# A change to a kernel

A Trainium2 kernel in Tile for eight cores. Each change is traced through the code before it is run; then its result is given, and at the end why.

## The inputs

From the reference program:

~~~python
kernel_name = 'mk_hybrid_d1_jaxref_r8_6f90a3'
~~~

The reference program's inputs, by name, type and shape, before any split over the cores:

~~~text
L0_attn_a_x: bfloat16 [4, 1024, 128]
L0_attn_a_w_attn: bfloat16 [256, 128]
L0_attn_a_b_attn: bfloat16 [256]
L0_attn_a_w_k2: bfloat16 [128, 128]
L0_attn_a_b_k2: bfloat16 [128]
L0_attn_a_w_proj: bfloat16 [128, 128]
L0_attn_a_b_proj: bfloat16 [128]
L0_attn_b_W_in: bfloat16 [128, 512]
L0_attn_b_conv_w: bfloat16 [256, 1, 4]
L0_attn_b_conv_b: bfloat16 [256]
L0_attn_b_W_x: bfloat16 [256, 96]
L0_attn_b_W_dt: bfloat16 [64, 256]
L0_attn_b_b_dt: bfloat16 [256]
L0_attn_b_A_log: bfloat16 [256, 16]
L0_attn_b_D: bfloat16 [256]
L0_attn_b_W_out: bfloat16 [256, 128]
L0_ffn_sw1: bfloat16 [128, 256]
L0_ffn_sw2: bfloat16 [128, 256]
L0_ffn_sw3: bfloat16 [256, 128]
L0_ffn_ew1: bfloat16 [8, 128, 256]
L0_ffn_ew2: bfloat16 [8, 128, 256]
L0_ffn_ew3: bfloat16 [8, 256, 128]
L0_ffn_rw: bfloat16 [128, 8]
L0_ffn_rb: bfloat16 [8]
~~~

## The kernel

This version passes the check below. Parts that the changes do not touch are left out, as marked.

~~~python
import contextlib
import numpy as np
from concourse import mybir, bass
from concourse.libnrt import PhysicalAddress
from concourse.kernels.custom_comms.operand import DstId, remote_transfer
from concourse.kernels.custom_comms.subchip_allgather import plan
# ... lines 7 to 13 stand in the diff
SC = 8.0 ** -0.5
def input_shard_spec():
    return {
        "L0_attn_a_x": (("core_a", "core_b"), None, None),
        "L0_attn_a_w_k2": ("hbm", None),
        "L0_attn_a_b_k2": ("hbm",),
        "L0_attn_b_W_dt": (None, "hbm"),
        "L0_attn_b_b_dt": ("hbm",),
        "L0_attn_b_A_log": ("hbm", None),
        "L0_attn_b_D": ("hbm",),
    }
class K:
    pass
def kernel(tc, ins, outs):
    nc = tc.nc
    V, S, G, PE = nc.vector, nc.scalar, nc.gpsimd, nc.tensor
    i_ = lambda n: ins["L0_" + n]
    k = K()
    with contextlib.ExitStack() as st:
        P = st.enter_context(tc.sbuf_pool(name="sb", bufs=1))
        PS = st.enter_context(tc.psum_pool(name="ps", bufs=1))
        DR = st.enter_context(tc.tile_pool(name="dr", bufs=1, space=bass.MemoryType.DRAM))
        def sb(name, shape, dt=HF, bufs=1):
# ... lines 37 to 53 stand in the diff
                k.table = "exp"
        def silu_table():
# ... lines 56 to 66 stand in the diff
        def send(slot, src_of, dst_of):
            for arm in tc.SwitchCoreId([mybir.EngineType.Pool], n=128):
                me = plan(2, 0)[arm.pa.phys]
                tr = []
                for d, w in enumerate(me.writes):
                    pa = PhysicalAddress.from_phys(w.dst)
                    tr.append(remote_transfer(
                        dst_ids=[DstId(rid=pa.rid, pnc=pa.pnc)], dma_engine_mask=w.engines,
                        remote_sem=cc.sems[slot].sem, src=src_of(d), dst=dst_of(me.rank)))
                cc.remote_dma_fused(tr)
        pid = nc.sync.partition_id()
# ... lines 78 to 80 left out
        ra = pida % 2
        nra = 1 - ra
        table = np.zeros((128, 128 + 128 + 128 + 8 + 256 + 9), np.float32)
        ii = np.arange(128)
        table[:, 0:128] = np.eye(128)
        for a in range(128):
            for b in range(128):
                if a // 32 == b // 32 and a % 32 < 8 and b % 32 < 8:
                    table[a, 128 + b] = 1.0
                if a < b:
                    table[a, 256 + b] = 1.0
        table[:, 384:392] = np.arange(8)[None]
        for f in range(64):
            h, i = f // 8, f % 8
            table[f, 392 + (h // 4) * 128 + 32 * (h % 4) + i] = 1.0
        table[8::32, 648] = 1.0
        for f in range(64):
            table[f, 649 + f // 8] = 1.0
# ... lines 99 to 102 left out
        tabd = nc.inline_tensor(table, name="tabd")
        vsd = nc.inline_tensor(vs, name="vsd")
        xt = sb("xt", [128, 8, D], BF)
        xv = i_("attn_a_x")[0, :, :].rearrange("(n p) d -> p n d", p=128)
        nc.sync.dma_start(out=xt[:, 0:4, :], in_=xv[:, 0:4, :])
        tab = sb("tab", [128, 657], F32)
        nc.scalar.dma_start(out=tab[:], in_=tabd[:, :])
        wnat = sb("wnat", [64, 3, D], BF)
        wa = i_("attn_a_w_attn")
        nc.sync.dma_start(out=wnat[:, 0, :], in_=wa[bass.ds(r * 64, 64), :])
        nc.sync.dma_start(out=wnat[:, 1, :], in_=wa[bass.ds(r * 64 + 128, 64), :])
        nc.scalar.dma_start(out=wnat[:, 2, :], in_=i_("attn_a_w_k2")[:, :])
        bnat = sb("bnat", [64, 3], BF)
        ba = i_("attn_a_b_attn").rearrange("(a b) -> a b", b=1)
        nc.sync.dma_start(out=bnat[:, 0:1], in_=ba[bass.ds(r * 64, 64), :])
        nc.sync.dma_start(out=bnat[:, 1:2], in_=ba[bass.ds(r * 64 + 128, 64), :])
        nc.scalar.dma_start(out=bnat[:, 2:3], in_=i_("attn_a_b_k2").rearrange("(a b) -> a b", b=1)[:, :])
# ... lines 120 to 128 stand in the diff
        nc.sync.dma_start(out=bpr[:], in_=i_("attn_a_b_proj").rearrange("(a b) -> a b", a=1)[:, :])
        w1 = sb("w1", [128, 9, 256], BF)
        w2 = sb("w2", [128, 9, 256], BF)
        w3 = sb("w3", [128, 9, 2, D], BF)
        rw = sb("rw", [128, 8], BF)
        rb = sb("rb", [1, 8], BF)
        nc.sync.dma_start(out=rw[:], in_=i_("ffn_rw")[:, :])
        nc.sync.dma_start(out=rb[:], in_=i_("ffn_rb").rearrange("(a b) -> a b", a=1)[:, :])
        nc.sync.dma_start(out=w1[:, 8, :], in_=i_("ffn_sw1")[:, :])
        nc.sync.dma_start(out=w2[:, 8, :], in_=i_("ffn_sw2")[:, :])
        nc.sync.dma_start(out=w3[:, 8], in_=i_("ffn_sw3")[:, :].rearrange("(a p) d -> p a d", p=128))
        nc.sync.dma_start(out=w1[:, 0:8, :], in_=i_("ffn_ew1")[:, :, :].rearrange("e p h -> p e h"))
        nc.sync.dma_start(out=w2[:, 0:8, :], in_=i_("ffn_ew2")[:, :, :].rearrange("e p h -> p e h"))
        for a in range(2):
            nc.sync.dma_start(out=w3[:, 0:8, a, :], in_=i_("ffn_ew3")[:, a * 128:(a + 1) * 128, :].rearrange("e p d -> p e d"))
        winx = sb("winx", [128, 2, D], BF)
        winz = sb("winz", [128, D], BF)
        cwb = sb("cwb", [128, 2, D, 4], BF)
        cb = sb("cb", [128, 2], BF)
        wx = sb("wx", [128, 2, 96], BF)
        wdt = sb("wdt", [64, D], BF)
        bdt = sb("bdt", [1, D], BF)
        alog = sb("alog", [128, 16], BF)
        dcol = sb("dcol", [128, 1], BF)
        wo = sb("wo", [128, 2, D], BF)
# ... lines 154 to 156 left out
        for o, rr in enumerate((r, nr)):
            nc.sync.dma_start(out=winx[:, o, :], in_=win[:, bass.ds(rr * 128, 128)])
            nc.sync.dma_start(out=cwb[:, o], in_=cw[:, bass.ds(rr * 128, 128), :].to_broadcast([128, 128, 4]))
            nc.sync.dma_start(out=cb[:, o:o + 1], in_=cbd[bass.ds(rr * 128, 128), :])
            nc.sync.dma_start(out=wx[:, o, :], in_=i_("attn_b_W_x")[bass.ds(rr * 128, 128), :])
        nc.sync.dma_start(out=winz[:], in_=win[:, bass.ds(r * 128 + 256, 128)])
        nc.sync.dma_start(out=wdt[:], in_=i_("attn_b_W_dt")[:, :])
        nc.sync.dma_start(out=bdt[:], in_=i_("attn_b_b_dt").rearrange("(a b) -> a b", a=1)[:, :])
        nc.sync.dma_start(out=alog[:], in_=i_("attn_b_A_log")[:, :])
        nc.sync.dma_start(out=dcol[:], in_=i_("attn_b_D").rearrange("(a b) -> a b", b=1)[:, :])
        nc.sync.dma_start(out=wo[:], in_=i_("attn_b_W_out")[:, :].rearrange("(a p) d -> p a d", p=128))
        idf = tab[:, 0:128]
        blockm = tab[:, 128:256]
        strict = tab[:, 256:384]
        row8 = tab[:, 648:649]
        headsel = tab[0:64, 649:657]
        iota8 = tab[:, 384:392]
        idb = sb("idb", [128, 128], BF)
        idh = sb("idh", [128, 128])
        selb = sb("selb", [64, 256], BF)
        vselh = sb("vselh", [128, 64])
        ones = sb("ones", [1, 512])
        G.memset(ones[:], 1.0)
        nhalf = sb("nhalf", [128, 8], F32)
        G.memset(nhalf[:], -0.5)
        V.tensor_copy(idh[:], idf)
        V.tensor_copy(idb[:], idf)
# ... lines 184 to 190 stand in the diff
            for t in range(n):
                V.bn_stats(stt[:, t, :], xin[:, t, :])
                V.bn_aggr(mv[:, t, :], stt[:, t, :])
            G.tensor_scalar(ve[:, 0:n], mv[:, 0:n, 1], 1e-5, None, op0=O.add)
            G.tensor_tensor(ve[:, 0:n], ve[:, 0:n], nhalf[:, 0:n], op=O.pow)
# ... lines 196 to 207 stand in the diff
        V.tensor_scalar(bcol[:, :, 1], bcol[:, :, 1], row8, None, op0=O.add)
        bt = sb("bt", [128, 2], F32)
        V.tensor_scalar(bt[:], bcol[:, :, 2], 0.01 * SC, None, op0=O.mult)
        xn = sb("xn", [128, 8, D])
        xnT = sb("xnT", [128, T + 1])
        qT = sb("qT", [128, 2, T])
        kT = sb("kT", [128, 2, T])
        qaT = sb("qaT", [128, 2, T])
        kaT = sb("kaT", [128, 2, T])
        katok = sb("katok", [128, 8, 256])
        vaug = sb("vaug", [128, 8, 8, 32])
        vsh = sb("vsh", [128, 8, 64])
        yar = sb("yar", [128, 8, 8, 32])
        eau = sb("eau", [128, 8, 8, 32])
# ... lines 222 to 258 stand in the diff
            n = len(ts)
# ... lines 260 to 266 stand in the diff
                V.tensor_copy(katok[:, 4 * hf:4 * hf + 4, g * 128:(g + 1) * 128], ps[:, 0:512].rearrange("p (t f) -> p t f", t=4))
        class Attn:
# ... lines 269 to 280 stand in the diff
                self.i += 1
                off, segs = 0, []
                for kb, dq in pk:
                    segs.append((kb, dq, off, L - 128 * dq))
# ... lines 285 to 291 stand in the diff
                            j = 2 * jp + jj
                            rows = slice(32 * j, 32 * j + 9)
                            PE.matmul(s_[:, jj, o:o + w], lhsT=kT[rows, g, kb * 128:kb * 128 + 128],
                                      rhs=qT[rows, g, c * L + 128 * dq:c * L + L], start=True, stop=True, tile_position=(32 * j, 0))
                    S.activation(pt[:, :, 0:off], s_[:, :, 0:off], A.Exp, scale=SC)
                    for kb, dq, o, w in segs:
                        if kb >= self.kb0:
                            G.affine_select(out=pt[:, :, o:o + 128], in_=pt[:, :, o:o + 128], pattern=[[0, 2], [1, 128]],
                                            compare_op=O.is_ge, fill=0.0, base=0, channel_multiplier=-1)
                    pts.append(pt)
# ... lines 302 to 317 stand in the diff
                    if self.i < len(self.work):
# ... lines 319 to 371 stand in the diff
                        if k.S is not None:
                            PE.matmul(so, lhsT=idh[:], rhs=k.S[:, g, :], start=False, stop=(g == 1))
# ... lines 374 to 380 stand in the diff
                    for j in range(4):
# ... lines 382 to 487 stand in the diff
        dd = sb("dd", [128, 128])
        dcf = sb("dcf", [128, 1], F32)
        k.h = None
        def late_consts():
# ... lines 492 to 498 stand in the diff
            bpr2 = sb("bpr2", [1, D], F32)
            G.tensor_scalar(bpr2[:], bpr[:], 2.0, None, op0=O.mult)
            G.tensor_copy(bprh[:], bpr2[:])
            G.memset(xm[0][:, 0:3], 0.0)
            S.activation(na[:], alog[:], A.Exp)
            G.tensor_scalar(na[:], na[:], -1.0, None, op0=O.mult)
            for o in range(2):
                for q in range(4):
                    G.tensor_tensor(wk[:, o, q, :], winx[:, o, :], cwb[:, o, :, q], op=O.mult)
            G.tensor_copy(cbf[:], cb[:])
# ... lines 509 to 668 stand in the diff
~~~

## The check

Each version is built for the chip and then run in the instruction-level simulator with its race detector on. The run must end, and the outputs must be finite and agree with the reference within bounds. A version can fail by a data race, a semaphore race, a deadlock, NaN or inf, wrong values, a read of memory that it has not written, or a refusal by the build. The simulator fills memory that was never written with NaN and refuses most reads of bytes that still belong to an earlier tile. Tile gives a tile its slot at its first write; tiles of one tag take their slots in the order in which the code first writes them, while other ready work may be reordered; a deadlock over slots is found when the kernel is built.

## Change 1, to the kernel above

~~~diff
--- before.py
+++ after.py
@@ -7,7 +7,7 @@
 A = mybir.ActivationFunctionType
 O = mybir.AluOpType
 BF, HF, F32, U32 = mybir.dt.bfloat16, mybir.dt.float16, mybir.dt.float32, mybir.dt.uint32
-T, D, NCH = 1024, 128, 2
+T, D, NCH = 1024, 128, 4
 L = T // NCH
 LO = L // 2
 NT, NO = L // 128, LO // 128
@@ -37,17 +37,8 @@
             return P.tile(shape, dt, tag=name, name=name, bufs=bufs)
         def pt_(tag, bufs, shape=None, dt=F32):
             return PS.tile(shape or [128, 512], dt, tag=tag, name=tag, bufs=bufs)
-        def sc():
-            return pt_("sc", 2, [128, 2, 512])
-        def pv():
-            return pt_("pv", 1)
-        def ab(c, dt=F32):
-            if c:
-                return pt_("sc", 2, [128, 2, 512] if dt == F32 else [128, 2, 1024], dt)[:, 0, :]
+        def ab(dt=F32):
             return pt_("ab", 2, [128, 512] if dt == F32 else [128, 1024], dt)
-        mm = ab
-        def acc(c):
-            return pv() if c else pt_("acc", 1)
         def exp_table():
             if k.table != "exp":
                 S.preload_act_table_set("natural_log_exp_and_others")
@@ -56,11 +47,11 @@
             if k.table != "silu":
                 S.preload_act_table_set("silu_and_others")
                 k.table = "silu"
-        k.table = None
+        k.table = "exp"
         yfull = [sb(f"yfull{c}", [128, 2, 2, LO]) for c in range(NCH)]
         xm = [sb(f"xm{c}", [128, 3 + L]) for c in range(NCH)]
         yrec = [sb(f"yrec{c}", [128, 2, LO]) for c in range(NCH)]
-        every = [sb(f"every{c}", [128, 8, NO * D], BF) for c in range(NCH)]
+        every = [sb(f"every{c}", [128, 8, D], BF) for c in range(NCH)]
         cc = st.enter_context(tc.collective(
             replica_groups=[list(range(8))],
             shared_outs=[t[:] for t in yfull + xm + yrec + every], sems=4 * NCH))
@@ -120,9 +111,9 @@
         vsel32 = sb("vsel32", [128, 64], F32)
         nc.scalar.dma_start(out=vsel32[:], in_=vsd[bass.ds(ra * 128, 128), :])
         nc.sync.dma_start(out=xt[:, 4:8, :], in_=xv[:, 4:8, :])
-        xo = sb("xo", [128, NCH, NO, D], BF)
+        xo = sb("xo", [128, NCH, D], BF)
         for c in range(NCH):
-            nc.scalar.dma_start(out=xo[:, c], in_=i_("attn_a_x")[0, bass.ds(ra * LO + c * L, LO), :].rearrange("(n p) d -> p n d", p=128))
+            nc.scalar.dma_start(out=xo[:, c], in_=i_("attn_a_x")[0, bass.ds(ra * LO + c * L, LO), :])
         wpn = sb("wpn", [128, D], BF)
         nc.sync.dma_start(out=wpn[:], in_=i_("attn_a_w_proj")[:, :])
         bpr = sb("bpr", [1, D], BF)
@@ -184,7 +175,7 @@
         V.tensor_copy(selb[:], tab[0:64, 392:648])
         V.tensor_copy(vselh[:], vsel32[:])
         S.preload_act_table_set("exp_and_others")
-        def layernorm(xin, n, xout, name):
+        def layernorm(xin, n, xout):
             stt = sb("stt", [128, 8, 6], F32, 2)
             mv = sb("mv", [128, 8, 2], F32, 2)
             ve = sb("ve", [128, 8], F32, 2)
@@ -196,12 +187,13 @@
             for t in range(n):
                 V.tensor_scalar(xout[:, t, :], xin[:, t, :], mv[:, t, 0:1], ve[:, t:t + 1], op0=O.subtract, op1=O.mult)
         wpad = sb("wpad", [128, 3, 256], BF)
+        ps = pt_("sc", 2, [128, 2, 512])
         for m in range(3):
-            ps = ab(0)
-            PE.matmul(ps[:, 0:256], lhsT=wnat[:, m, :], rhs=selb[:], start=True, stop=True)
-            S.copy(wpad[:, m, :], ps[:, 0:256])
+            PE.matmul(ps[:, m // 2, (m % 2) * 256:(m % 2) * 256 + 256], lhsT=wnat[:, m, :], rhs=selb[:], start=True, stop=True)
+        S.copy(wpad[:, 0:2, :].rearrange("p a b -> p (a b)"), ps[:, 0, :])
+        S.copy(wpad[:, 2, :], ps[:, 1, 0:256])
         bcol = sb("bcol", [128, 2, 3], F32)
-        ps = mm(0)
+        ps = ab()
         for g in range(2):
             PE.matmul(ps[:, 3 * g:3 * g + 3], lhsT=selb[:, g * 128:(g + 1) * 128], rhs=bnat[:], start=(g == 0), stop=(g == 1))
         V.tensor_copy(bcol[:], ps[:, 0:6].rearrange("p (g m) -> p g m", g=2))
@@ -222,37 +214,37 @@
         k.S = None
         def xnorm(hf):
             tl = slice(4 * hf, 4 * hf + 4)
-            layernorm(xt[:, tl], 4, xn[:, tl], "a")
-            ps = mm(hf, HF)
+            layernorm(xt[:, tl], 4, xn[:, tl])
+            ps = ab(HF)
             for t in range(4):
                 PE.transpose(ps[:, t * 128:(t + 1) * 128], xn[:, 4 * hf + t, :], idh[:])
             V.tensor_copy(xnT[:, hf * 512:(hf + 1) * 512], ps[:, 0:512])
         def qkv(hf):
             cs = slice(hf * 512, hf * 512 + 512)
-            ps = mm(0)
+            for g in range(2):
+                gs = slice(g * 128, g * 128 + 128)
+                p1 = ab()
+                PE.matmul(p1[:], lhsT=wpad[:, 0, gs], rhs=xnT[:, cs], start=True, stop=True)
+                V.tensor_scalar(qT[:, g, cs], p1[:], bcol[:, g, 0:1], None, op0=O.add)
+                p1 = ab()
+                PE.matmul(p1[:], lhsT=wpad[:, 1, gs], rhs=xnT[:, cs], start=True, stop=True)
+                S.activation(kT[:, g, cs], p1[:], A.Identity, bias=bcol[:, g, 1:2])
+        def vproj(hf):
+            ps = ab()
             for t in range(4):
                 PE.matmul(ps[:, t * 64:(t + 1) * 64], lhsT=xnT[:, hf * 512 + t * 128:hf * 512 + t * 128 + 128], rhs=vselh[:], start=(t == 0), stop=(t == 3))
-            for g in range(2):
-                gs = slice(g * 128, g * 128 + 128)
-                p1 = ab(0)
-                PE.matmul(p1[:], lhsT=wpad[:, 0, gs], rhs=xnT[:, cs], start=True, stop=True)
-                V.tensor_scalar(qT[:, g, cs], p1[:], bcol[:, g, 0:1], None, op0=O.add)
-                p1 = ab(0)
-                PE.matmul(p1[:], lhsT=wpad[:, 1, gs], rhs=xnT[:, cs], start=True, stop=True)
-                S.activation(kT[:, g, cs], p1[:], A.Identity, bias=bcol[:, g, 1:2])
-                if g == 0:
-                    V.tensor_copy(vaug[:, 4 * hf:4 * hf + 4, :, 0:8], ps[:, 0:256].rearrange("p (t h i) -> p t h i", t=4, h=8))
+            V.tensor_copy(vaug[:, 4 * hf:4 * hf + 4, :, 0:8], ps[:, 0:256].rearrange("p (t h i) -> p t h i", t=4, h=8))
         def qkv2(hf):
             cs = slice(hf * 512, hf * 512 + 512)
             for g in range(2):
                 gs = slice(g * 128, g * 128 + 128)
                 V.scalar_tensor_tensor(qaT[:, g, cs], qT[:, g, cs], 0.02, qT[:, g, cs], op0=O.mult, op1=O.min)
-                p2 = ab(0)
+                p2 = ab()
                 PE.matmul(p2[:], lhsT=wpad[:, 2, gs], rhs=xnT[:, cs], start=True, stop=True)
                 S.activation(kaT[:, g, cs], p2[:], A.Tanh, bias=bt[:, g:g + 1], scale=0.01 * SC)
                 V.tensor_scalar(kaT[:, g, cs], kaT[:, g, cs], 0.5 * SC, 0.5 * SC, op0=O.mult, op1=O.add)
         def vshift(ts):
-            ps = mm(0)
+            ps = ab()
             for t in ts:
                 o = t * 128 + 1
                 PE.matmul(ps[:, (t - ts[0]) * 64:(t - ts[0] + 1) * 64], lhsT=xnT[:, o:o + 128], rhs=vselh[:], start=(t == ts[0]), stop=(t == ts[-1]))
@@ -260,7 +252,7 @@
             V.tensor_copy(vsh[:, ts[0]:ts[0] + n, :], ps[:, 0:n * 64].rearrange("p (t f) -> p t f", t=n))
         def katoks(hf):
             for g in range(2):
-                ps = mm(0, HF)
+                ps = ab(HF)
                 for t in range(4):
                     o = hf * 512 + t * 128
                     PE.transpose(ps[:, t * 128:(t + 1) * 128], kaT[:, g, o:o + 128], idh[:])
@@ -269,12 +261,11 @@
             def __init__(self, c):
                 self.c, self.kb0 = c, c * NT
                 kb0 = self.kb0
-                packs = [[(kb, 0)] for kb in range(kb0)] + [[(kb0, 0)], [(kb0 + 1, 1), (kb0 + 3, 3)], [(kb0 + 2, 2)]]
+                packs = [[(2 * i, 0), (2 * i + 1, 0)] for i in range(c)] + [[(kb0, 0), (kb0 + 1, 1)]]
                 self.work = [(g, pk) for g in range(2) for pk in packs]
                 self.i = 0
                 self.pend = []
-                self.y = [None, None]
-                self.done = [False, False]
+                self.y = None
             def score(self):
                 c = self.c
                 g, pk = self.work[self.i]
@@ -285,7 +276,7 @@
                     off += L - 128 * dq
                 pts = []
                 for jp in range(2):
-                    s_ = sc()
+                    s_ = pt_("sc", 2, [128, 2, 512])
                     pt = sb("pt", [128, 2, 512], BF, 6)
                     for kb, dq, o, w in segs:
                         for jj in range(2):
@@ -302,16 +293,12 @@
                 self.pend.append((g, pts, segs))
             def pvmm(self):
                 g, pts, segs = self.pend.pop(0)
-                first = self.y[g] is None
-                if first:
-                    self.y[g] = pv()
+                if self.y is None:
+                    self.y = pt_("pv", 1)
                 for kb, dq, o, w in segs:
                     for j in range(4):
-                        PE.matmul(self.y[g][32 * j:32 * j + 32, 128 * dq:512], lhsT=vaug[:, kb, 4 * g + j, :], rhs=pts[j // 2][:, j % 2, o:o + w],
-                                  start=first, stop=(kb == self.kb0 + 2), tile_position=(0, 32 * j))
-                    first = False
-                if segs[0][0] == self.kb0 + 2:
-                    self.finish(g)
+                        PE.matmul(self.y[32 * j:32 * j + 32, g * L + 128 * dq:g * L + L], lhsT=vaug[:, kb, 4 * g + j, :], rhs=pts[j // 2][:, j % 2, o:o + w],
+                                  start=(kb == 0), stop=(kb == self.kb0 + 1), tile_position=(0, 32 * j))
             def step(self, n=1):
                 exp_table()
                 for _ in range(n):
@@ -319,53 +306,49 @@
                         self.score()
                         if len(self.pend) > 1:
                             self.pvmm()
-                    elif self.pend:
-                        self.pvmm()
-            def finish(self, g):
+            def finish(self):
+                while self.i < len(self.work):
+                    self.step()
+                while self.pend:
+                    self.pvmm()
                 kb0 = self.kb0
                 ysb = sb("ysb", [128, 512], F32, 2)
-                V.tensor_copy(ysb[:], self.y[g][:])
-                ytp = mm(self.c)
-                for t in range(NT):
-                    PE.transpose(ytp[:, t * 128:(t + 1) * 128], ysb[:, t * 128:(t + 1) * 128], idf)
-                rec = sb("rec", [128, NT, 4], F32, 2)
-                yt4 = ytp[:].rearrange("p (t j i) -> p t j i", t=NT, j=4)
+                V.tensor_copy(ysb[:], self.y[:])
+                ytp = ab()
+                for g in range(2):
+                    for t in range(NT):
+                        PE.transpose(ytp[:, (t * 2 + g) * 128:(t * 2 + g + 1) * 128], ysb[:, g * L + t * 128:g * L + (t + 1) * 128], idf)
+                rec = sb("rec", [128, NT, 8], F32, 2)
+                yt4 = ytp[:].rearrange("p (t h i) -> p t h i", t=NT, h=8)
                 V.reciprocal(rec[:], yt4[:, :, :, 8])
                 tsl = slice(kb0, kb0 + NT)
-                for t in range(NT):
-                    V.tensor_tensor(yar[:, kb0 + t, 4 * g:4 * g + 4, 0:8], yt4[:, t, :, 0:8], rec[:, t, :].unsqueeze(2).to_broadcast([128, 4, 8]), op=O.mult)
-                V.tensor_tensor(eau[:, tsl, 4 * g:4 * g + 4, 0:8], vsh[:, tsl].rearrange("p t (h i) -> p t h i", h=8)[:, :, 4 * g:4 * g + 4],
-                                yar[:, tsl, 4 * g:4 * g + 4, 0:8], op=O.subtract)
-        def ma_scores(c, tp):
+                V.tensor_tensor(yar[:, tsl, :, 0:8], yt4[:, :, :, 0:8], rec[:].unsqueeze(3).to_broadcast([128, NT, 8, 8]), op=O.mult)
+                V.tensor_tensor(eau[:, tsl, :, 0:8], vsh[:, tsl].rearrange("p t (h i) -> p t h i", h=8), yar[:, tsl, :, 0:8], op=O.subtract)
+        def ma_scores(c):
             ma = sb("ma", [128, 4, 4, 128], HF, 2)
             for jp in range(2):
-                s_ = [ab(0), ab(0)] if c == 0 else None
-                if c:
-                    s2 = sc()
-                    s_ = [s2[:, 0, :], s2[:, 1, :]]
+                s_ = pt_("sc", 2, [128, 2, 512])
                 for tt in range(2):
-                    t = c * NT + 2 * tp + tt
+                    t = c * NT + tt
                     ts = slice(t * 128, t * 128 + 128)
                     for g in range(2):
                         for jj in range(2):
                             j = 2 * jp + jj
                             rows = slice(32 * j, 32 * j + 8)
-                            PE.matmul(s_[jj][:, tt * 256 + g * 128:tt * 256 + g * 128 + 128], lhsT=kaT[rows, g, ts], rhs=qaT[rows, g, ts],
+                            PE.matmul(s_[:, jj, tt * 256 + g * 128:tt * 256 + g * 128 + 128], lhsT=kaT[rows, g, ts], rhs=qaT[rows, g, ts],
                                       start=True, stop=True, tile_position=(32 * j, 0))
-                if c:
-                    V.tensor_tensor(ma[:, 2 * jp:2 * jp + 2].rearrange("p j a q -> p (j a) q"), s2[:].rearrange("p j (a q) -> p (j a) q", q=128), strict.unsqueeze(1).to_broadcast([128, 8, 128]), op=O.mult)
-                else:
-                    for jj in range(2):
-                        V.tensor_tensor(ma[:, 2 * jp + jj], s_[jj][:].rearrange("p (a q) -> p a q", q=128), strict.unsqueeze(1).to_broadcast([128, 4, 128]), op=O.mult)
+                V.tensor_tensor(ma[:, 2 * jp:2 * jp + 2].rearrange("p j a q -> p (j a) q"), s_[:].rearrange("p j (a q) -> p (j a) q", q=128),
+                                strict.unsqueeze(1).to_broadcast([128, 8, 128]), op=O.mult)
             return ma
-        def ma_out(c, tp, ma, ysend):
-            yT = pv()
+        def ma_out(c, ma):
+            ysend = sb("ysend", [128, 2, 2, LO], HF, 2)
+            yT = pt_("pv", 1)
             for tt in range(2):
-                t = c * NT + 2 * tp + tt
+                t = c * NT + tt
                 ts = slice(t * 128, t * 128 + 128)
                 sn = None
                 if t < 7:
-                    sp = mm(c)
+                    sp = ab()
                     for g in range(2):
                         so = sp[:, g * 128:g * 128 + 128]
                         PE.matmul(so, lhsT=katok[:, t, g * 128:g * 128 + 128], rhs=eau[:, t, 4 * g:4 * g + 4, :].rearrange("p j i -> p (j i)"), start=(g == 0), stop=(g == 1 and k.S is None))
@@ -374,7 +357,7 @@
                     sn = sb("Sst", [128, 2, 128], HF, 3)
                     V.tensor_tensor(sn[:], sp[:, 0:256].rearrange("p (g f) -> p g f", g=2), blockm.unsqueeze(1).to_broadcast([128, 2, 128]), op=O.mult)
                 for g in range(2):
-                    yo = yT[:, g * 256 + tt * 128:g * 256 + tt * 128 + 128]
+                    yo = yT[:, tt * 256 + g * 128:tt * 256 + g * 128 + 128]
                     PE.matmul(yo, lhsT=yar[:, t, 4 * g:4 * g + 4, :].rearrange("p j i -> p (j i)"), rhs=idh[:], start=(tt == 0 and g == 0), stop=False)
                     if k.S is not None:
                         PE.matmul(yo, lhsT=k.S[:, g, :], rhs=qaT[:, g, ts], start=False, stop=False)
@@ -382,106 +365,98 @@
                         PE.matmul(yo[32 * j:32 * j + 32], lhsT=eau[:, t, 4 * g + j, :], rhs=ma[:, j, tt * 2 + g, :], start=False, stop=(tt == 1 and g == 1), tile_position=(0, 32 * j))
                 if sn is not None:
                     k.S = sn
-            half, pos = (2 * tp) // NO, (2 * tp) % NO
-            V.tensor_copy(ysend[:, half, :, pos * 128:pos * 128 + 256], yT[:].rearrange("p (g t) -> p g t", g=2))
-        def ma_all(c, mid=None):
-            ysend = sb("ysend", [128, 2, 2, LO], HF, 2)
-            for tp in range(NT // 2):
-                ma_out(c, tp, ma_scores(c, tp), ysend)
-                if mid:
-                    mid()
+            V.tensor_copy(ysend[:].rearrange("p a g t -> p (a g t)"), yT[:])
+            return ysend
+        def e1(c, ysend):
             send(c, lambda d: ysend[:, d], lambda s: yfull[c][:, s])
-        x1 = [sb(f"x1_{c}", [128, NO, D], F32) for c in range(NCH)]
-        x2 = [sb(f"x2_{c}", [128, NO, D], F32) for c in range(NCH)]
-        x3 = [sb(f"x3_{c}", [128, NO, D], F32) for c in range(NCH)]
+        x1 = [sb(f"x1_{c}", [128, D], F32) for c in range(NCH)]
+        x2 = [sb(f"x2_{c}", [128, D], F32) for c in range(NCH)]
+        x3 = [sb(f"x3_{c}", [128, D], F32) for c in range(NCH)]
+        x4 = [sb(f"x4_{c}", [128, D], BF) for c in range(NCH)]
         wpp = sb("wpp", [128, 4, 128], BF)
         bprh = sb("bprh", [1, D], BF)
         def proj(c):
-            cc.wait_inc(cc.sems[c], 16, acquire=[yfull[c][:]])
-            ps = mm(c)
-            for t in range(NO):
-                o = ps[:, t * 128:(t + 1) * 128]
-                PE.matmul(o, lhsT=ones[:, 0:128], rhs=bprh[:], start=(t == 0), stop=False)
-                for s in range(2):
-                    for g in range(2):
-                        PE.matmul(o, lhsT=yfull[c][:, s, g, t * 128:(t + 1) * 128], rhs=wpp[:, 2 * s + g, :], start=False, stop=(t == NO - 1 and s == 1 and g == 1))
-            V.tensor_tensor(x1[c][:].rearrange("p t d -> p (t d)"), ps[:, 0:LO], xo[:, c].rearrange("p t d -> p (t d)"), op=O.add)
-        def ffn_head(c, xin):
+            cc.wait_inc(cc.sems[c], 16, acquire=[yfull[c][:]], expected_ns=2500)
+            ps = ab()
+            PE.matmul(ps[:, 0:128], lhsT=ones[:, 0:128], rhs=bprh[:], start=True, stop=False)
+            for s in range(2):
+                for g in range(2):
+                    PE.matmul(ps[:, 0:128], lhsT=yfull[c][:, s, g, :], rhs=wpp[:, 2 * s + g, :], start=False, stop=(s == 1 and g == 1))
+            V.tensor_tensor(x1[c][:], ps[:, 0:128], xo[:, c], op=O.add)
+        def normT(xin, name):
+            xf = sb("xf", [128, 1, D], HF, 2)
+            layernorm(xin[:].unsqueeze(1), 1, xf)
+            ps = ab(HF)
+            PE.transpose(ps[:, 0:128], xf[:, 0, :], idh[:])
+            xT = sb(name, [128, LO], HF, 2)
+            V.tensor_copy(xT[:], ps[:, 0:128])
+            return xT
+        def ffn_head(xin):
             f = K()
-            f.c, f.xin = c, xin
-            xf = sb("xf", [128, NO, D], HF, 2)
-            layernorm(xin, NO, xf, "f")
-            ps = mm(c, HF)
-            for t in range(NO):
-                PE.transpose(ps[:, t * 128:(t + 1) * 128], xf[:, t, :], idh[:])
-            xT = f.xT = sb("xT", [128, LO], HF, 2)
-            V.tensor_copy(xT[:], ps[:, 0:LO])
-            lg = mm(c)
-            for t in range(NO):
-                o = lg[:, t * 8:t * 8 + 8]
-                PE.matmul(o, lhsT=xT[:, t * 128:(t + 1) * 128], rhs=rw[:], start=(t == 0), stop=False)
-                PE.matmul(o, lhsT=ones[:, 0:128], rhs=rb[:], start=False, stop=(t == NO - 1))
-            lgs = sb("lgs", [128, NO, 8], F32, 2)
-            mx = sb("mx", [128, NO, 8], F32, 2)
-            mi = sb("mi", [128, NO, 8], U32, 2)
-            mf = sb("mf", [128, NO, 2], F32, 2)
-            gd = sb("gd", [128, NO], F32, 2)
-            gw = sb("gw", [128, NO, 2], F32, 2)
-            g1 = sb("g1", [128, NO, 8], F32, 2)
-            g2 = sb("g2", [128, NO, 8], F32, 2)
-            gt = f.gt = sb("gt", [128, NO, 8], HF, 2)
-            V.tensor_copy(lgs[:], lg[:, 0:NO * 8].rearrange("p (t e) -> p t e", t=NO))
-            for t in range(NO):
-                V.max(mx[:, t, :], lgs[:, t, :])
-                V.max_index(mi[:, t, :], mx[:, t, :], lgs[:, t, :])
-            V.tensor_copy(mf[:], mi[:, :, 0:2])
-            V.tensor_tensor(gd[:], mx[:, :, 0], mx[:, :, 1], op=O.subtract)
+            f.xin = xin
+            xT = f.xT = normT(xin, "xT")
+            lg = ab()
+            PE.matmul(lg[:, 0:8], lhsT=xT[:], rhs=rw[:], start=True, stop=False)
+            PE.matmul(lg[:, 0:8], lhsT=ones[:, 0:128], rhs=rb[:], start=False, stop=True)
+            lgs = sb("lgs", [128, 8], F32, 2)
+            mx = sb("mx", [128, 8], F32, 2)
+            mi = sb("mi", [128, 8], U32, 2)
+            mf = sb("mf", [128, 2], F32, 2)
+            gd = sb("gd", [128, 1], F32, 2)
+            gw = sb("gw", [128, 2], F32, 2)
+            g1 = sb("g1", [128, 8], F32, 2)
+            g2 = sb("g2", [128, 8], F32, 2)
+            gt = f.gt = sb("gt", [128, 8], HF, 2)
+            V.tensor_copy(lgs[:], lg[:, 0:8])
+            V.max(mx[:], lgs[:])
+            V.max_index(mi[:], mx[:], lgs[:])
+            V.tensor_copy(mf[:], mi[:, 0:2])
+            V.tensor_tensor(gd[:], mx[:, 0:1], mx[:, 1:2], op=O.subtract)
             silu_table()
             S.activation(gd[:], gd[:], A.Tanh, scale=0.5)
-            V.tensor_scalar(gw[:, :, 0], gd[:], 0.5, 0.5, op0=O.mult, op1=O.add)
-            V.tensor_scalar(gw[:, :, 1], gd[:], -0.5, 0.5, op0=O.mult, op1=O.add)
-            for t in range(NO):
-                V.tensor_scalar(g1[:, t, :], iota8, mf[:, t, 0:1], gw[:, t, 0:1], op0=O.is_equal, op1=O.mult)
-                V.tensor_scalar(g2[:, t, :], iota8, mf[:, t, 1:2], gw[:, t, 1:2], op0=O.is_equal, op1=O.mult)
+            V.tensor_scalar(gw[:, 0:1], gd[:], 0.5, 0.5, op0=O.mult, op1=O.add)
+            V.tensor_scalar(gw[:, 1:2], gd[:], -0.5, 0.5, op0=O.mult, op1=O.add)
+            V.tensor_scalar(g1[:], iota8, mf[:, 0:1], gw[:, 0:1], op0=O.is_equal, op1=O.mult)
+            V.tensor_scalar(g2[:], iota8, mf[:, 1:2], gw[:, 1:2], op0=O.is_equal, op1=O.mult)
             V.tensor_tensor(gt[:], g1[:], g2[:], op=O.add)
+            f.xg = sb("xg", [128, 8, LO], HF, 2)
             return f
-        def ffn_body(f, xout, mid=None):
-            c, xT, gt = f.c, f.xT, f.gt
-            xg = sb("xg", [128, 8, LO], HF, 1)
-            da = acc(c)
+        def gates(f):
+            for eh in range(2):
+                s_ = ab()
+                for e4 in range(4):
+                    PE.matmul(s_[:, e4 * 128:(e4 + 1) * 128], lhsT=f.gt[:, 4 * eh + e4:4 * eh + e4 + 1].to_broadcast([128, 128]), rhs=idh[:], start=(e4 == 0), stop=(e4 == 3))
+                V.tensor_tensor(f.xg[:, 4 * eh:4 * eh + 4, :], s_[:].rearrange("p (b c) -> p b c", b=4), f.xT[:].unsqueeze(1).to_broadcast([128, 4, LO]), op=O.mult)
+        def ffn_body(f, xout):
+            silu_table()
+            items = [(e, h) for e in [8] + list(range(8)) for h in range(2)]
+            grps = [items[0:2]] + [items[2 + 4 * i:6 + 4 * i] for i in range(4)]
+            da = pt_("acc", 1)
             pend = []
-            silu_table()
-            def down(last):
-                e, h, hh = pend.pop(0)
-                for t in range(NO):
-                    PE.matmul(da[:, t * 128:(t + 1) * 128], lhsT=hh[:, t * 128:(t + 1) * 128], rhs=w3[:, e, h, :],
-                              start=(e == 8 and h == 0 and t == 0), stop=(last and t == NO - 1))
-            for e in [8] + list(range(8)):
-                if e % 2 == 0 and e < 8:
-                    s_ = ab(c)
-                    for e4 in range(2):
-                        for t in range(NO):
-                            o = e4 * LO + t * 128
-                            PE.matmul(s_[:, o:o + 128], lhsT=gt[:, t, e + e4:e + e4 + 1].to_broadcast([128, 128]), rhs=idh[:],
-                                      start=(e4 == 0 and t == 0), stop=(e4 == 1 and t == NO - 1))
-                    V.tensor_tensor(xg[:, e:e + 2, :], s_[:, 0:2 * LO].rearrange("p (b c) -> p b c", b=2), xT[:].unsqueeze(1).to_broadcast([128, 2, LO]), op=O.mult)
-                xr = xT[:] if e == 8 else xg[:, e, :]
-                for h in range(2):
-                    s_ = ab(c)
-                    PE.matmul(s_[:, 0:LO], lhsT=w1[:, e, h * 128:(h + 1) * 128], rhs=xT[:], start=True, stop=True)
-                    PE.matmul(s_[:, 256:256 + LO], lhsT=w2[:, e, h * 128:(h + 1) * 128], rhs=xr, start=True, stop=True)
-                    sl = sb("sl", [128, LO], HF, 4)
-                    S.activation(sl[:], s_[:, 0:LO], A.Silu)
-                    hh = sb("hh", [128, LO], HF, 4)
-                    V.tensor_tensor(hh[:], sl[:], s_[:, 256:256 + LO], op=O.mult)
-                    pend.append((e, h, hh))
-                    if len(pend) > 2:
-                        down(False)
-                if mid:
-                    mid()
+            def down():
+                its, hh = pend.pop(0)
+                for i, (e, h) in enumerate(its):
+                    PE.matmul(da[:, 0:128], lhsT=hh[:, i * 128:(i + 1) * 128], rhs=w3[:, e, h, :], start=(e == 8 and h == 0), stop=(e == 7 and h == 1))
+            for gi, its in enumerate(grps):
+                n = len(its) * 128
+                pa = ab()
+                for i, (e, h) in enumerate(its):
+                    PE.matmul(pa[:, i * 128:(i + 1) * 128], lhsT=w1[:, e, h * 128:(h + 1) * 128], rhs=f.xT[:], start=True, stop=True)
+                sl = sb("sl", [128, 512], HF, 3)
+                S.activation(sl[:, 0:n], pa[:, 0:n], A.Silu)
+                pb = ab()
+                for i, (e, h) in enumerate(its):
+                    PE.matmul(pb[:, i * 128:(i + 1) * 128], lhsT=w2[:, e, h * 128:(h + 1) * 128], rhs=f.xT[:] if e == 8 else f.xg[:, e, :], start=True, stop=True)
+                hh = sb("hh", [128, 512], HF, 3)
+                V.tensor_tensor(hh[:, 0:n], sl[:, 0:n], pb[:, 0:n], op=O.mult)
+                pend.append((its, hh))
+                if gi == 0:
+                    gates(f)
+                if len(pend) > 1:
+                    down()
             while pend:
-                down(len(pend) == 1)
-            V.tensor_tensor(xout[:].rearrange("p t d -> p (t d)"), da[:, 0:LO], f.xin[:].rearrange("p t d -> p (t d)"), op=O.add)
+                down()
+            V.tensor_tensor(xout[:], da[:, 0:128], f.xin[:], op=O.add)
         wk = sb("wk", [128, 2, 4, D])
         cbf = sb("cbf", [128, 2], F32)
         na = sb("na", [128, 16], F32)
@@ -492,7 +467,7 @@
             wpz = sb("wpz", [128, 4, 4, 32], BF)
             G.memset(wpz[:], 0.0)
             G.tensor_copy(wpz[:, :, :, 0:8], wpn[:].rearrange("p (s j i) -> p s j i", s=4, j=4))
-            ps = mm(0, BF)
+            ps = ab(BF)
             for s in range(4):
                 PE.transpose(ps[:, s * 128:(s + 1) * 128], wpz[:, s].rearrange("p j i -> p (j i)"), idb[:])
             V.tensor_copy(wpp[:].rearrange("p s d -> p (s d)"), ps[:, 0:512])
@@ -509,160 +484,139 @@
             G.tensor_copy(dcf[:], dcol[:])
             G.tensor_scalar(dd[:], idf, dcf[:, 0:1], None, op0=O.mult)
         def mamba_in(c):
-            xf = sb("xf2", [128, NO, D], HF, 2)
-            layernorm(x2[c], NO, xf, "m")
-            ps = mm(c, HF)
-            for t in range(NO):
-                PE.transpose(ps[:, t * 128:(t + 1) * 128], xf[:, t, :], idh[:])
-            xT = sb("xT2", [128, LO], HF, 2)
-            V.tensor_copy(xT[:], ps[:, 0:LO])
+            xT = normT(x2[c], "xT2")
             send(NCH + c, lambda d: xT[:], lambda s: xm[c][:, 3 + s * LO:3 + (s + 1) * LO])
         class Mamba:
             def __init__(self, c):
                 self.c = c
             def head(self):
                 c = self.c
-                cc.wait_inc(cc.sems[NCH + c], 16, acquire=[xm[c][:]])
+                cc.wait_inc(cc.sems[NCH + c], 16, acquire=[xm[c][:]], expected_ns=2500)
                 if c:
                     V.tensor_copy(xm[c][:, 0:3], xm[c - 1][:, L:L + 3])
                 silu_table()
-                xc = self.xc = sb("xc", [128, 2, 512], HF, 2)
+                xc = self.xc = sb("xc", [128, 2, L], HF, 2)
+                s_ = ab()
                 for o in range(2):
-                    s_ = ab(c)
                     for q in range(4):
-                        PE.matmul(s_[:], lhsT=wk[:, o, q, :], rhs=xm[c][:, q:q + L], start=(q == 0), stop=(q == 3))
-                    S.activation(xc[:, o, :], s_[:], A.Silu, bias=cbf[:, o:o + 1])
-                zp = ab(c)
-                PE.matmul(zp[:], lhsT=winz[:], rhs=xm[c][:, 3:3 + L], start=True, stop=True)
-                self.zs = sb("zs", [128, 512], HF, 2)
-                S.activation(self.zs[:], zp[:], A.Silu)
-                xd = mm(c)
+                        PE.matmul(s_[:, o * L:(o + 1) * L], lhsT=wk[:, o, q, :], rhs=xm[c][:, q:q + L], start=(q == 0), stop=(q == 3))
                 for o in range(2):
-                    PE.matmul(xd[0:96, :], lhsT=wx[:, o, :], rhs=xc[:, o, :], start=(o == 0), stop=(o == 1))
-                xds = self.xds = sb("xds", [96, 512], HF, 2)
-                V.tensor_copy(xds[:], xd[0:96, :])
-                scr = DR.tile([32, 512], HF, tag=f"scr{c}", name=f"scr{c}")
+                    S.activation(xc[:, o, :], s_[:, o * L:(o + 1) * L], A.Silu, bias=cbf[:, o:o + 1])
+                zp = ab()
+                PE.matmul(zp[:, 0:L], lhsT=winz[:], rhs=xm[c][:, 3:3 + L], start=True, stop=True)
+                self.zs = sb("zs", [128, L], HF, 2)
+                S.activation(self.zs[:], zp[:, 0:L], A.Silu)
+                xd = ab()
+                for o in range(2):
+                    PE.matmul(xd[0:96, 0:L], lhsT=wx[:, o, :], rhs=xc[:, o, :], start=(o == 0), stop=(o == 1))
+                xds = self.xds = sb("xds", [96, L], HF, 2)
+                V.tensor_copy(xds[:], xd[0:96, 0:L])
+                scr = DR.tile([32, L], HF, tag=f"scr{c}", name=f"scr{c}")
                 nc.sync.dma_start(out=scr[:, :], in_=xds[64:96, :])
-                self.bcs = []
-                for q in range(4):
-                    bc = sb("bc", [128, 2, 4, 512], HF, 2)
+                self.bc = [sb("bcB", [128, 16, L], HF, 1), sb("bcC", [128, 16, L], HF, 1)]
+                for h in range(2):
                     for w in range(2):
-                        nc.sync.dma_start(out=bc[:, w], in_=scr[16 * w + 4 * q:16 * w + 4 * q + 4, :].unsqueeze(0).to_broadcast([128, 4, 512]))
-                    self.bcs.append(bc)
+                        nc.sync.dma_start(out=self.bc[w][:, 8 * h:8 * h + 8], in_=scr[16 * w + 8 * h:16 * w + 8 * h + 8, :].unsqueeze(0).to_broadcast([128, 8, L]))
             def softplus(self):
-                c, xc, xds = self.c, self.xc, self.xds
-                dl = ab(c)
-                PE.matmul(dl[:], lhsT=bdt[:], rhs=ones[:], start=True, stop=False)
-                PE.matmul(dl[:], lhsT=wdt[:], rhs=xds[0:64, :], start=False, stop=True)
-                t1 = sb("t1", [128, 512], F32)
-                self.delta = delta = sb("delta", [128, 512], F32, 2)
-                S.activation(t1[:], dl[:], A.Abs)
+                xc, xds = self.xc, self.xds
+                dl = ab()
+                PE.matmul(dl[:, 0:L], lhsT=bdt[:], rhs=ones[:, 0:L], start=True, stop=False)
+                PE.matmul(dl[:, 0:L], lhsT=wdt[:], rhs=xds[0:64, :], start=False, stop=True)
+                t1 = sb("t1", [128, L], F32, 2)
+                self.delta = delta = sb("delta", [128, L], F32, 2)
+                S.activation(t1[:], dl[:, 0:L], A.Abs)
                 exp_table()
                 S.activation(t1[:], t1[:], A.Exp, scale=-1.0)
                 S.activation(t1[:], t1[:], A.Ln, bias=1.0)
-                V.scalar_tensor_tensor(delta[:], dl[:], 0.0, t1[:], op0=O.max, op1=O.add)
-                self.u = sb("u", [128, 512], HF, 2)
+                V.scalar_tensor_tensor(delta[:], dl[:, 0:L], 0.0, t1[:], op0=O.max, op1=O.add)
+                self.u = sb("u", [128, L], HF, 2)
                 V.tensor_tensor(self.u[:], delta[:], xc[:, 0, :], op=O.mult)
-                self.yp = acc(c)
-                PE.matmul(self.yp[:], lhsT=dd[:], rhs=xc[:, 0, :], start=True, stop=False)
                 self.hn = sb("hn", [128, 16], HF, 2)
-            def quad(self, q, mid=None):
+                self.hc = sb("hc", [128, 16, L], HF, 1)
+            def quad(self, q):
                 exp_table()
-                dA = sb("dA", [128, 4, 512], HF, 2)
-                bb = sb("bb", [128, 4, 512], HF, 2)
-                hs = sb("hs", [128, 4, 512], HF, 2)
-                hc = sb("hc", [128, 4, 512], HF, 2)
+                dA = sb("dA", [128, 4, L], HF, 4)
+                bb = sb("bb", [128, 4, L], HF, 2)
+                hs = sb("hs", [128, 4, L], HF, 2)
+                n4 = slice(4 * q, 4 * q + 4)
                 for n in range(4):
                     S.activation(dA[:, n, :], self.delta[:], A.Exp, scale=na[:, 4 * q + n:4 * q + n + 1])
-                    if mid:
-                        mid()
-                for p in range(2):
-                    G.tensor_tensor(bb[:, 2 * p:2 * p + 2], self.bcs[q][:, 0, 2 * p:2 * p + 2], self.u[:].unsqueeze(1).to_broadcast([128, 2, 512]), op=O.mult)
+                G.tensor_tensor(bb[:], self.bc[0][:, n4], self.u[:].unsqueeze(1).to_broadcast([128, 4, L]), op=O.mult)
                 for n in range(4):
                     V.tensor_tensor_scan(hs[:, n, :], dA[:, n, :], bb[:, n, :], 0.0 if k.h is None else k.h[:, 4 * q + n:4 * q + n + 1], O.mult, O.add)
-                V.tensor_tensor(hc[:], hs[:], self.bcs[q][:, 1], op=O.mult)
-                V.tensor_copy(self.hn[:, 4 * q:4 * q + 4], hs[:, :, 511])
-                for n in range(4):
-                    PE.matmul(self.yp[:], lhsT=idh[:], rhs=hc[:, n, :], start=False, stop=(q == 3 and n == 3))
+                V.tensor_tensor(self.hc[:, n4], hs[:], self.bc[1][:, n4], op=O.mult)
+                V.tensor_copy(self.hn[:, n4], hs[:, :, L - 1])
             def tail(self):
                 k.h = self.hn
                 c = self.c
-                ym = sb("ym", [128, 512], HF, 2)
-                V.tensor_tensor(ym[:], self.yp[:], self.zs[:], op=O.mult)
+                yp = ab()
+                PE.matmul(yp[:, 0:L], lhsT=dd[:], rhs=self.xc[:, 0, :], start=True, stop=False)
+                for n in range(16):
+                    PE.matmul(yp[:, 0:L], lhsT=idh[:], rhs=self.hc[:, n, :], start=False, stop=(n == 15))
+                ym = sb("ym", [128, L], HF, 2)
+                V.tensor_tensor(ym[:], yp[:, 0:L], self.zs[:], op=O.mult)
                 send(2 * NCH + c, lambda d: ym[:, d * LO:(d + 1) * LO], lambda s: yrec[c][:, s])
         def mamba_out(c):
-            cc.wait_inc(cc.sems[2 * NCH + c], 16, acquire=[yrec[c][:]])
-            ps = mm(c)
-            for t in range(NO):
-                for s in range(2):
-                    PE.matmul(ps[:, t * 128:(t + 1) * 128], lhsT=yrec[c][:, s, t * 128:(t + 1) * 128], rhs=wo[:, s, :], start=(t == 0 and s == 0), stop=(t == NO - 1 and s == 1))
-            V.tensor_tensor(x3[c][:].rearrange("p t d -> p (t d)"), ps[:, 0:LO], x2[c][:].rearrange("p t d -> p (t d)"), op=O.add)
-        ov = outs[0][:, :, :].rearrange("b (c n p) d -> c p b n d", c=NCH, p=128)
-        x4s = [sb(f"x4_{c}", [128, NO, D], BF) for c in range(NCH)]
+            cc.wait_inc(cc.sems[2 * NCH + c], 16, acquire=[yrec[c][:]], expected_ns=2500)
+            ps = ab()
+            for s in range(2):
+                PE.matmul(ps[:, 0:128], lhsT=yrec[c][:, s, :], rhs=wo[:, s, :], start=(s == 0), stop=(s == 1))
+            V.tensor_tensor(x3[c][:], ps[:, 0:128], x2[c][:], op=O.add)
+        ov = outs[0][:, :, :].rearrange("b (c r p) d -> c p b r d", c=NCH, p=128)
         def bcast(c):
-            cc.remote_dma_broadcast_einops(every[c][:], x4s[c][:].rearrange("p t d -> p (t d)"), remote_sem=cc.sems[3 * NCH + c], repeat="R p f -> S p R f")
+            cc.remote_dma_broadcast_einops(every[c][:], x4[c][:], remote_sem=cc.sems[3 * NCH + c], repeat="R p f -> S p R f")
         def store(c):
             cc.wait_inc(cc.sems[3 * NCH + c], 16, acquire=[every[c][:]])
-            ev = every[c][:].rearrange("p (b r) (t d) -> p b (r t) d", b=4, t=NO)
-            for b in range(4):
-                (nc.sync if b % 2 else nc.scalar).dma_start(out=ov[c, :, b], in_=ev[:, b])
+            ev = every[c][:].rearrange("p (b r) d -> p b r d", b=4)
+            for r_ in range(2):
+                nc.sync.dma_start(out=ov[c, :, :, r_], in_=ev[:, :, r_])
         with tc.manual_schedule(engines={mybir.EngineType.Activation}):
             G.memset(xnT[:, T:T + 1], 0.0)
             xnorm(0)
             G.memset(vaug[:], 0.0)
             G.memset(vaug[:, :, :, 8:9], 1.0)
             qkv(0)
-            a0 = Attn(0)
-            a0.step(1)
+            vproj(0)
+            qkv2(0)
+            AT = [Attn(c) for c in range(NCH)]
+            M = [Mamba(c) for c in range(NCH)]
+            AT[0].step(1)
+            G.memset(yar[:], 0.0)
+            G.memset(eau[:], 0.0)
+            vshift([0, 1, 2])
+            katoks(0)
+            AT[0].finish()
+            e1(0, ma_out(0, ma_scores(0)))
             xnorm(1)
-            G.memset(yar[:], 0.0)
-            qkv2(0)
-            a0.step(2)
-            G.memset(eau[:], 0.0)
-            vshift([0, 1, 2, 3])
-            katoks(0)
-            a0.step(2)
             qkv(1)
-            a0.step(4)
+            vproj(1)
+            qkv2(1)
             late_consts()
-            qkv2(1)
-            a1 = Attn(1)
-            a1.step(1)
-            ma_all(0, lambda: a1.step(2))
-            proj(0)
-            a1.step(2)
-            vshift([4, 5, 6, 7])
+            vshift([3, 4, 5, 6, 7])
             katoks(1)
-            f0 = ffn_head(0, x1[0])
-            ffn_body(f0, x2[0])
-            mamba_in(0)
-            a1.step(20)
-            m0 = Mamba(0)
-            m0.head()
-            m0.softplus()
-            ma_all(1)
-            m0.quad(0)
-            m0.quad(1)
-            proj(1)
-            f1 = ffn_head(1, x1[1])
-            ffn_body(f1, x2[1])
-            mamba_in(1)
-            m0.quad(2)
-            m0.quad(3)
-            m0.tail()
-            mamba_out(0)
-            f20 = ffn_head(0, x3[0])
-            m1 = Mamba(1)
-            m1.head()
-            ffn_body(f20, x4s[0])
-            m1.softplus()
-            for q in range(4):
-                m1.quad(q)
-            bcast(0)
-            store(0)
-            m1.tail()
-            mamba_out(1)
-            f21 = ffn_head(1, x3[1])
-            ffn_body(f21, x4s[1])
-            bcast(1)
-            store(1)
+            for c in range(NCH + 1):
+                if c and c < NCH:
+                    AT[c].step(1)
+                if c:
+                    M[c - 1].softplus()
+                    for q in range(4):
+                        M[c - 1].quad(q)
+                        if c < NCH:
+                            AT[c].step(2)
+                if c and c < NCH:
+                    AT[c].finish()
+                    e1(c, ma_out(c, ma_scores(c)))
+                if c:
+                    M[c - 1].tail()
+                if c < NCH:
+                    proj(c)
+                    f = ffn_head(x1[c])
+                    ffn_body(f, x2[c])
+                    mamba_in(c)
+                    M[c].head()
+                if c:
+                    mamba_out(c - 1)
+                    f = ffn_head(x3[c - 1])
+                    ffn_body(f, x4[c - 1])
+                    bcast(c - 1)
+                    store(c - 1)
~~~

### Trace

1. The hunks in diff order.
 - Constants: NCH 2 to 4, so L=256, LO=128, NT=2, NO=1.
 - PSUM helpers: `sc`, `pv`, `mm`, `acc` go; `ab` keeps tag "ab" with 2 slots.
 - `k.table` starts as "exp"; `every` becomes [128,8,D]; `sems=4 * NCH` gives 16.
 - `xo` becomes [128,NCH,D]; `layernorm` loses `name`; `wpad` is built through one "sc" tile.
 - `xnorm`, `qkv`, new `vproj`, `qkv2`, `vshift`, `katoks` use `ab()`.
 - `Attn`: new packs, one `self.y` tile for both g, and a merged `finish`.
 - `ma_scores`, `ma_out`, `e1`: one call per chunk, "sc" and "pv" tags.
 - `proj`, `normT`, `ffn_head`, `gates`, `ffn_body`: one token tile; "xg" 2 slots, "sl" and "hh" 3.
 - Mamba: 256 columns, `bcB`/`bcC`/`hc` single-slot, `yp` moved to "ab".
 - `store`, `bcast`, and a new main loop over NCH+1.

2. PSUM space. "sc" is [128,2,512] F32, two banks in two slots, so 4. "pv" is 1, "ab" 2, "acc" 1. The total is 8 of the 8 banks. The half-precision form, [128,1024] at 2 bytes, is still 2 KiB. It fits exactly.

3. SBUF, old against new per partition. `every` 2·4096 against 4·2048. `yfull` 4096 against 4096. "bc" 2·8192 against `bcB`+`bcC` 2·8192. "hc" 2·4096 against 8192. "dA" 2·4096 against 4·2048. "xg" 4096 against 2·2048. "sl" and "hh" grow 1 KiB each; "bb", "hs", "xc", "zs", "ym" shrink by half. The net is a decrease.

4. Setup. For m=0,1,2 the matmuls land in bank 0 columns 0:256, bank 0 columns 256:512, and bank 1 columns 0:256. The `start=True` of m=1 clears bits of m=0, but the Trainium skill's PSUM page says bits are cleared and data kept, and m=0 accumulates nothing more. The copies read exactly the 512 and 256 written columns.

5. Score packs. c=0 has one pack [(0,0),(1,1)]: widths 256 and 128, `off`=384. c=3 has (0,1),(2,3),(4,5) at 512 columns and (6,0),(7,1) at 384. Do two row tiles write one bank? `s_[:, jj, ...]` puts j=2jp+jj in bank jj of the tile, so one bank sees a single `tile_position=(32 * j, 0)`. `ma_scores` has the same split. The diagonal masks apply at o=0 and o=256, both 128 wide.

6. `pvmm`. g=0 work precedes g=1 in `self.work`. For g=0, kb=0 starts each quadrant j over columns 0:256. For c=0, kb=1 adds on columns 128:256; for c=3, kb=1 to 5 add on all 256 and kb=7 on the upper half. The g=1 start then clears bits in the bank while g=0 is finished. Can a g=0 matmul come later? `pend` is a FIFO and matmuls complete in program order, so no partial sum is lost.

7. Finish. `ysb` holds g·256+t·128; `ytp` takes block (t·2+g), thus "(t h i)" gives h=4g+j and i up to 32. All 32 columns per head are written because `vaug` is memset whole. `yar` and `rec` operands have shape [128,2,8,8]; t and h have uniform steps in `yt4`, `yar` and `rec`, and only one input is PSUM. `yar` and `eau` memsets come earlier in program order.

8. Shift inputs. `vshift([0, 1, 2])` reaches column 2·128+1+127=384, inside the first half's 512. `vshift([3, 4, 5, 6, 7])` follows `xnorm(1)`, reads column 512 legally, and reaches 1024, the memset column; 5·64=320 PSUM columns fit. Chunk 1 needs `vsh` tile 3, written before the loop.

9. `ma_out`. Tile index t=2c+tt. The first `start` at tt=0, g=0 clears all four quadrants; the other three 128-column areas then find clear bits and overwrite. `ysend` is (a,g,t) with a=tt, since NO=1, matching `yT` columns tt·256+g·128. The "pv" slot alternates attention then `yT` in program order; `AT[c]` first writes its `y` after `ma_out(c-1)` has been copied out.

10. Activation tables. `k.table = "exp"` skips the natural-log set at first, with `exp_and_others` loaded. Does a Ln run under it? The first Ln is in `M[0].softplus` at c=1. By then `ffn_head` has called `silu_table`, so `AT[1].step(1)` loads `natural_log_exp_and_others`. At c=4 `softplus` itself calls `exp_table()` before Exp and Ln. Tanh in `qkv2` has the exp set, which the Trainium skill's ScalarE page lists with tanh. Closed.

11. FFN. `normT` passes [128,1,128] views, so `xin[:, t, :]` works. Groups are 2 items then four of 4, 18 in all. Group 0 allocates `pa`, `pb`, then `gates` takes two more "ab" tiles; each waits only for an earlier Silu or multiply. `xg` for e=0 to 7 is filled before group 1's `pb`. `da` starts at (8,0) and stops at (7,1), in FIFO order. "acc" has this one user.

12. Mamba. In `head` o=0 finishes before the o=1 start clears the bank. `bcB`/`bcC` of chunk c are loaded after the quads and tail of c-1 in the loop, so the single slot rotates by Tile's release. `hn` with 2 slots: `M[c+1]` reuses the slot of `M[c-1]`, whose readers were the scans of `M[c]`. `tail` reads all 16 rows of `hc`, written by four quads. `dl` keeps one "ab" slot until the `delta` write, and no "ab" tile intervenes that needs more than the other.

13. Exchanges. Slots c, 4+c, 8+c, 12+c are 0 to 15, each sent and waited once with 16, so no count is shared. Destinations `yfull[c]`, `xm[c]`, `yrec[c]`, `every[c]` are per chunk. `xm[c][:, 0:3]` is written locally, and columns 3:259 remotely.

14. Send sources. "ysend", "xT2" and "ym" have 2 slots, and now chunk 2 reuses chunk 0's. Does the overwrite wait for the outgoing read? `send` hands tile access patterns to `cc.remote_dma_fused` under Tile, which tracks write-after-read on tiles and makes all semaphores. The internals of that call are not printed, so the closure rests on Tile's tracking.

15. Output. `ov` is "b (c r p) d" with r=2, p=128; core 2b+r sends tokens c·256+r·128+p, and `xo` reads `ra * LO + c * L`. These agree. `expected_ns` is a keyword whose acceptance is not shown.

16. Forecast: no printed line yields a fault. The riskiest new access is the third write of "ysend", closed by Tile's dependency tracking of the send's source. The remaining doubt is the unseen remote-send internals and scheduler order across cores. Passing is expected.

Verdict before the run: it passes the check (chance of passing: 71 in 100).

### Result

The version passed the check.

## Why change 1 passed

A near version read memory that it had not written, or went out of bounds:

~~~text
concourse.bass_interp.WorkerFailure: Worker process crashed during simulation: 1 (exit code 1), 2 (exit code 1), 7 (exit code 1), 8 (exit code 1)
Worker 1 raised RuntimeError: Attempt to read data for sbuf tensor vsh_223 (id: 62) accessed memory that's partially uninitialized
(The other workers' errors are in this exception's `raised`, and on stderr.)
~~~

From that version to this one:

~~~diff
--- before.py
+++ after.py
@@ -593,4 +593,6 @@
             qkv2(1)
             late_consts()
+            vshift([3, 4, 5, 6, 7])
+            katoks(1)
             for c in range(NCH + 1):
                 if c and c < NCH:
@@ -604,7 +606,4 @@
                 if c and c < NCH:
                     AT[c].finish()
-                    if c == 1:
-                        vshift([3, 4, 5, 6, 7])
-                        katoks(1)
                     e1(c, ma_out(c, ma_scores(c)))
                 if c:
~~~

The easiest place to break is chunk 1's `finish`. With `NCH` = 4, `NT` is 2, so chunk 1 has `kb0` = 2 and `tsl` covers tiles 2 and 3. Its last line, the `V.tensor_tensor` into `eau[:, tsl, :, 0:8]`, reads `vsh[:, tsl]`.

The call `vshift([0, 1, 2])` writes only tiles 0 to 2. Tile 3 cannot join it: its shifted columns run from 385 to 512, and column 512 exists only after `xnorm(1)`. It therefore has to come from `vshift([3, 4, 5, 6, 7])`, which now stands before the loop and so before `AT[1].finish()`.

The near version called it under `if c == 1:`, one line after `AT[c].finish()`. At that read, tile 2 of `vsh` was written and tile 3 was not. This matches "vsh_223 ... partially uninitialized". The message names the tensor but no instruction; the reader is that `eau` subtraction, the only read of `vsh`: the left-out lines all stand before `vsh` is made.

Moving `katoks(1)` as well was not what cured this: `ma_out(1)` reads `katok` tiles 2 and 3, which `katoks(0)` writes.

The rule is the simulator's refusal to read unwritten bytes, stated by the check and the message. A dependency tracker orders a read only behind writes already issued in the code.

On a chip. No chip run of this version is shown, and a pass in the simulator leaves that open.

The trace in hindsight. The forecast was right. Step 8 decided it: "Chunk 1 needs `vsh` tile 3, written before the loop". The last step instead named the third write of "ysend" as the riskiest access; the near run points to `vsh`.

Step 6 is incomplete in "kb=1 to 5 add on all 256": it leaves out kb=6, which chunk 3 packs as (6,0), so kb=1 to 6 do, and only kb=7 takes the upper half alone.

The pass settles for the simulator the doubts about `expected_ns` and about reuse of the send sources, in steps 14 and 15. Step 14 rested on Tile's tracking, with the internals of `cc.remote_dma_fused` unprinted, and step 15's core numbering on `pida`, whose definition is not printed; `ra = pida % 2` is.

To carry over. When a change re-chunks a loop and a producer covers tiles in uneven groups, compute the tile range each chunk's consumer reads and check that every tile in it is written before that consumer in code order.
